# A change to a kernel

A Trainium2 kernel in raw Bass. Each change is traced through the code before it is run; then its result is given, and at the end why.

## The inputs

From the reference program:

~~~python
kernel_name = 'mk_gnn_resnorm_d4_gnn_r32_6cab62'
~~~

The reference program's inputs, by name, type and shape:

~~~text
x: float32 [3125, 16]
src: int32 [103125]
dst: int32 [103125]
edge_attr_16: float32 [103125, 16]
edge_type_8: int32 [103125]
edge_type_90: int32 [103125]
edge_weight: float32 [103125]
L0_gnn_weight: float32 [16]
L0_gnn_self_loop_weight: float32 []
L1_gnn_W_l: float32 [16, 16]
L1_gnn_b_l: float32 [16]
L1_gnn_W_r: float32 [16, 16]
L2_gnn_edge_emb: float32 [8, 256]
L2_gnn_w_ih: float32 [48, 16]
L2_gnn_w_hh: float32 [48, 16]
L2_gnn_b_ih: float32 [48]
L2_gnn_b_hh: float32 [48]
L3_gnn_Ws: float32 [16, 16]
L3_gnn_Wa: float32 [1, 48]
L3_gnn_weight: float32 [30, 16, 16]
L3_gnn_w_comp: float32 [90, 30]
~~~

## The kernel

This version passes the check below. Parts that the changes do not touch are left out, as marked.

~~~python
import concourse.bass as bass
from concourse import mybir
from contextlib import ExitStack
NODES, EDGES, D = 3125, 103125, 16
P = 128
HI = -(-NODES // P)
GROUPS = 5
BLOCKS = HI // GROUPS
SPAN = BLOCKS * P
PADDED = HI * P
TILES = -(-EDGES // P)
T = 13
FULL = EDGES // (P * T) * T
TAIL = EDGES - FULL * P
BATCHES = TILES // T
TURNS = BATCHES // 2
TYPES, RELS, BASES = 8, 90, 30
PARTS = 3
ROW3 = D + 1
CUT = 30
COLS = [PARTS * D + 1, PARTS * D, PARTS * D, PARTS * 2 * D]
STRIDE = [256, 256, 256, 512]
BANKS = [3, 3, 3, 5]
STAGES = 8
EPS = 1e-5
BY_DMA = [5, 5, 7, 7]
PICKS = [T - n for n in BY_DMA]
PICKED = max(PICKS)
TYPED = max(PICKS[2:])
BY_ACT = [12, 10, T, T]
PICK_BANKS = [2, 2, 1, 1]
PICK_STEP = [128, 128, 80, 80]
CODES = [1, 1, 2, 2]
GD = GROUPS * D
STEP2 = -(-NODES * 2 * P * T // EDGES)
STEP1 = STEP2 // 2
MARGIN = (P - STEP1) // 2
SPREAD = MARGIN + PADDED + 1
class Steps:
    def __init__(self, sem):
        self.sem, self.base, self.at, self.turn = sem, 0, 0, None
    def mark(self, ins):
        ins.then_inc(self.sem, 1)
        self.at += 1
    def value(self):
        return self.base + self.at + (0 if self.turn is None else self.turn)
def gnn_kernel(nc, a, tables, out):
    fp32, bf16, fp16, i32 = mybir.dt.float32, mybir.dt.bfloat16, mybir.dt.float16, mybir.dt.int32
    ALU, ACT, AX = mybir.AluOpType, mybir.ActivationFunctionType, mybir.AxisListType
    assert BATCHES * T == TILES and TURNS * 2 == BATCHES and BLOCKS * GROUPS == HI
    with ExitStack() as ctx:
        def sb(name, shape, dt=fp32):
            return ctx.enter_context(nc.sbuf_tensor(name, shape, dt))
        def sem(name):
            return ctx.enter_context(nc.semaphore(name))
        rows = [sb(f"row_number{k}", [P, TILES]) for k in range(3)]
        code = sb("code", [P, TILES])
# ... lines 58 to 67 left out
        own_codes = sb("own_codes", [P, 2, T])
# ... lines 69 to 86 left out
        at = (PICKED + 2 * TYPED) * P
        type_lookup = moving[:, 1, at:at + 2 * TYPED * P].rearrange("p (q e) -> p q e", q=2)
        at += 2 * TYPED * P
        distance = moving[:, 1, at:at + T * P]
        gates = moving[:, 0, 0:2 * HI * 4 * D].bitcast(fp32).rearrange("p (h c) -> p h c", h=HI)
        type_f = [moving[:].rearrange("p q c -> p (q c)")[:, 2 * k * TILES:2 * (k + 1) * TILES].bitcast(fp32) for k in range(2)]
        source_x = sb("source_x", [P, TYPED, D])
        source_tmp = sb("source_tmp", [P, TYPED, D])
        type_raw = [sb("emb_rows", [TYPES, D * D]), sb("wrel_by_rel", [RELS, D * D])]
        type_rest = sb("type_rest", [RELS, D * D])
        type_parts = [sb("emb_parts", [TYPES, PARTS, D * D], bf16), sb("wrel_parts", [RELS, PARTS, D * D], bf16)]
        spread = sb("spread", [P, SPREAD])
        xparts = sb("xparts", [P, BLOCKS, PARTS, GD], bf16)
        fold = sb("fold", [COLS[0], D + 1])
        block_code = sb("block_code", [P, GROUPS])
        bounds = sb("bounds", [P, 2])
        ones = sb("ones", [P, 1])
# ... lines 104 to 140 left out
        wrel_rows = sb("wrel_rows", [RELS, D * D])
        wrel = sb("wrel", [D, RELS, ROW3])
# ... lines 143 to 148 left out
        sums = ctx.enter_context(nc.psum_tensor("sums", [P, 5 * 512], fp32))
        nodes = ctx.enter_context(nc.psum_tensor("nodes", [P, 3, 512], fp32))
        cleared = sem("cleared")
        loaded = {n: sem(f"loaded_{n}") for n in ("dst", "src", "w", "types", "attr", "weights")}
# ... lines 153 to 174 left out
        wrel_out = sem("wrel_out")
        wrel_saved = sem("wrel_saved")
        wrel_loaded = sem("wrel_loaded")
# ... lines 178 to 196 left out
        by_rel_loaded = sem("by_rel_loaded")
# ... lines 198 to 209 left out
        def sums_of(layer):
            return sums[:, 0:BLOCKS * STRIDE[layer]].rearrange("p (j c) -> p j c", j=BLOCKS)
        def by_group(t):
            return t.rearrange("p (a j) d -> p j a d", j=BLOCKS)
        def part_of(layer, lo):
            c = COLS[layer]
            return sums_of(layer)[:, :, 0:GROUPS * c].rearrange("p j (a c) -> p j a c", a=GROUPS)[:, :, :, lo:lo + D]
        x = cat[:, :, 0:D]
        XPOSE = -(-HI // 4)
        GATES = -(-HI // 8)
# ... lines 220 to 225 left out
        def picked_rows(layer, q):
            at, n, step = 512 * PICK_BANKS[layer] * q, PICKS[layer], PICK_STEP[layer]
            return sums[:, at:at + n * step].rearrange("p (t c) -> p t c", t=n)[:, :, 0:GD]
        matrices = sums[:, 1024:1024 + TYPED * D * D]
        def lookup_of(layer):
            return lookup if layer < 2 else lookup_typed
        def windows_of(layer):
            return near_onehot if layer < 2 else near_onehot32
        def near_width(layer):
            return (COLS[0], COLS[1], D, 2 * D)[layer]
        def message32(layer, q):
            d = near_width(layer)
            return parts[:, q, 0:2 * T * d].bitcast(fp32).rearrange("p (t d) -> p t d", t=T)
        def window_sums(q, c):
            return nodes[0:c, q, 0:P]
        def folded(h, d):
            at = 512 * (h // T) + d * (h % T) if d == 2 * D else d * h
            return sums[:, at:at + d]
        def bank(name):
            return nodes[:, fill_no[name] % 3, :]
        def four(g):
            return range(4 * g, min(4 * g + 4, HI))
        block = ctx.enter_context(nc.Block())
        @block.sync
        def _(sp):
            def load_edges(tile, name, s, width=1):
                sp.dma_start(tile[:, 0:FULL * width], a[name]).then_inc(s, 16)
                whole = TAIL // T
                sp.dma_start(tile[0:whole, FULL * width:TILES * width],
                             a[name + "_tail"][0:whole * T * width].rearrange("(p t) -> p t", p=whole)).then_inc(s, 16)
                sp.dma_start(tile[whole:whole + 1, FULL * width:(FULL + TAIL - whole * T) * width],
                             a[name + "_tail"][whole * T * width:TAIL * width].rearrange("(p t) -> p t", p=1)).then_inc(s, 16)
# ... lines 258 to 264 left out
            w = [(l0_w[:], a["L0_gnn_weight"].partition_broadcast(P)),
                 (l0_self[:], a["L0_gnn_self_loop_weight"].partition_broadcast(P)),
                 (l1_w[0:D, :], a["W_rT"]), (l1_w[D:2 * D, :], a["W_lT"]),
                 (l1_b[:], a["L1_gnn_b_l"].partition_broadcast(P)),
                 (emb[:], a["L2_gnn_edge_embT"]),
                 (gate_w[0:D, 0:2 * D], a["w_hhT"][:, 0:2 * D]), (gate_w[0:D, 3 * D:4 * D], a["w_hhT"][:, 2 * D:3 * D]),
                 (gate_w[D:2 * D, 0:3 * D], a["w_ihT"]),
                 (b_ih[:], a["L2_gnn_b_ih"].partition_broadcast(P)), (b_hh[:], a["L2_gnn_b_hh"].partition_broadcast(P)),
                 (type_raw[0][:], a["L2_gnn_edge_emb"]),
                 (ws[:], a["L3_gnn_Ws"]), (waT[:], a["WaT"]), (compT[:], a["w_compT"]), (bases[:], a["bases"])]
            for dst, src in w:
                sp.dma_start(dst, src).then_inc(loaded["weights"], 16)
            load_edges(edge_i["type8"], "edge_type_8", loaded["types"])
            load_edges(edge_i["type90"], "edge_type_90", loaded["types"])
            load_edges(attr[:].rearrange("p t d -> p (t d)"), "edge_attr_16", loaded["attr"], D)
            sp.wait_ge(wrel_out, 1)
            sp.dma_start(tables["wrel"].rearrange("(i r o) -> r i o", i=D, r=RELS),
                         wrel_rows[:].rearrange("r (i o) -> r i o", i=D)).then_inc(wrel_saved, 16)
            sp.wait_ge(wrel_saved, 16)
            sp.dma_start(wrel[:, :, 0:D], tables["wrel"].rearrange("(r i o) -> i r o", r=RELS, i=D)).then_inc(wrel_loaded, 16)
            sp.dma_start(type_raw[1][:], tables["wrel"].rearrange("(r c) -> r c", r=RELS)).then_inc(by_rel_loaded, 16)
            whole = TILES // P
            for k in range(3):
                sp.wait_ge(codesT_part, 2 * (k + 1))
                codes = tables["codes"][k * TILES * P:(k + 1) * TILES * P].rearrange("(t p) -> t p", p=P)
                sp.dma_start(codes[0:whole * P, :].rearrange("(c t) p -> t c p", t=P), codesT[:, k, 0:whole, :]).then_inc(codesT_saved, 16)
                sp.dma_start(codes[whole * P:TILES, :], codesT[0:TILES - whole * P, k, whole, :]).then_inc(codesT_saved, 16)
# ... lines 292 to 295 left out
            def send_codes(layer):
                n = PICKS[layer] * P
                def send(b, q):
                    at = b * (T * P) + BY_DMA[layer] * P
                    sp.dma_start(code_all[:, q, 0:n], tables["codes"][bass.ds(at, n)].partition_broadcast(P)).then_inc(code_all_ready[q], 16)
                    if CODES[layer] == 2:
                        at = at + (layer - 1) * TILES * P
                        sp.dma_start(type_all[:, q, 0:n], tables["codes"][bass.ds(at, n)].partition_broadcast(P)).then_inc(code_all_ready[q], 16)
                if layer:
                    sp.wait_ge(lookup_ready, layer * BATCHES)
                send(0, 0)
                send(1, 1)
                with sp.Fori(0, TURNS - 1) as i:
                    for q in range(2):
                        sp.wait_ge(lookup_ready, i * 2 + (layer * BATCHES + q + 1))
                        send(i * 2 + 2 + q, q)
            with sp.If_eq(is_far, 0):
                send_codes(0)
            sp.wait_ge(cat_ready, 1)
            sp.dma_start(tables["rows1"].rearrange("(h p) d -> p h d", p=P), x).then_inc(table1_saved, 16)
            with sp.If_eq(is_far, 0):
                send_codes(1)
            sp.wait_ge(wrel_ready, 1)
            sp.dma_start(tables["wrel_split"].rearrange("i (k c) -> i k c", k=PARTS), wrel_split).then_inc(wrel_parked, 16)
            sp.wait_ge(wrel_parked, 16)
            sp.wait_ge(table_staged, 1)
            sp.dma_start(tables["rows2"].rearrange("(h p t) d -> p h (t d)", p=P, t=TYPES), table2).then_inc(table2_saved, 16)
            with sp.If_eq(is_far, 0):
                send_codes(2)
            sp.wait_ge(cat_ready, 4)
            split = tables["wrel_split"].rearrange("i (k c) -> i k c", k=PARTS)
            for k in range(PARTS):
                for part in range(2):
                    at = (part * PARTS + k) * D
                    sp.dma_start(w_parts12[at:at + D, :], split[:, part, :]).then_inc(wrel_stacked, 16)
                sp.dma_start(w_part3[k * D:(k + 1) * D, :], split[:, 2, :]).then_inc(wrel_stacked, 16)
            rows3 = tables["rows3"].rearrange("(h p r) d -> h p (r d)", p=P, r=RELS)
# ... lines 333 to 343 left out
        def _(pool):
            nc.gpsimd.iota(count_i[:], pattern=[[1, BLOCKS * P]], base=0, channel_multiplier=0).then_inc(iota_done, 1)
            nc.gpsimd.iota(diff[:], pattern=[[1, P]], base=0, channel_multiplier=-1,
                           allow_small_or_imprecise_dtypes=True).then_inc(iota_done, 1)
            nc.gpsimd.iota(starts, pattern=[[STEP2, TURNS], [STEP1, 2], [0, T]], base=-MARGIN,
                           channel_multiplier=0).then_inc(starts_done, 1)
            pool.wait_ge(far_ready, 1)
            is_far = pool.alloc_register("is_far_pool")
            pool.reg_load(is_far, far[0:1, 0:1])
            def gather(layer, tiles, near):
                table = (a["x"], tables["rows1"], tables["rows2"], tables["rows3"])[layer]
                width = ROW3 if layer == 3 else D
# ... lines 356 to 378 left out
        def _(act):
            def evacuate(name, dst, src, done, value):
                act.wait_ge(filled, fill_no[name] + 1)
                nc.scalar.copy(dst, src).then_inc(done, 1)
                act.wait_ge(done, value)
                act.sem_inc(emptied[fill_no[name] % 3], 1)
            def transpose_out(step, rows, base):
                for g in range(XPOSE):
                    n = 128 * len(four(g))
                    evacuate(f"{step}_xpose{g}", catT[0:rows, 512 * g:512 * g + n],
                             bank(f"{step}_xpose{g}")[0:rows, 0:n], catT_ready, base + g + 1)
            near = Steps(near_act_step)
            def near_feed(layer):
                numbers = rows[max(0, layer - 1)]
                def fill(b, q):
                    near.mark(nc.scalar.copy(row_ring[:, q, :], numbers[:, bass.ds(b * T, T)]))
                    near.mark(nc.scalar.copy(code_ring[:, q, :], code[:, bass.ds(b * T, T)]))
                    act.wait_ge(near.sem, near.value())
                    act.sem_inc(ring_ready, 1)
                def windows(b, q):
                    act.wait_ge(added, b + (layer * BATCHES + 1))
                    n = BY_ACT[layer]
                    for t in range(n):
                        last = nc.scalar.activation(distance[:, t * P:(t + 1) * P], count[:, 0:P], ACT.Abs,
                                                    bias=code_ring[:, q, t:t + 1], scale=-1.0)
                    near.mark(last)
                    act.wait_ge(near.sem, near.value())
                    nc.scalar.activation(windows_of(layer)[:, q, 0:n, :].rearrange("p t c -> p (t c)"), distance[:, 0:n * P], ACT.Relu,
                                         bias=1.0, scale=-1.0).then_inc(windows_ready, 1)
# ... lines 408 to 421 left out
            def feed(layer):
                with act.If_eq(is_far, 0):
                    near_feed(layer)
                with act.Else():
                    far_feed(layer)
            def far_feed(layer):
                numbers = rows[max(0, layer - 1)]
                with act.Fori(0, TURNS) as i:
                    for q in range(2):
                        act.wait_ge(taken, i * 2 + (layer * BATCHES + q + 1))
                        nc.scalar.copy(row_ring[:, q, :], numbers[:, bass.ds(i * (2 * T) + q * T, T)]).then_inc(act_step, 1)
                        nc.scalar.copy(code_ring[:, q, :], code[:, bass.ds(i * (2 * T) + q * T, T)]).then_inc(act_step, 1)
                        act.wait_ge(act_step, i * 4 + (layer * 2 * BATCHES + 2 * q + 2))
                        act.sem_inc(ring_ready, 1)
            def root(k):
                act.wait_ge(var_ready, k)
                nc.scalar.activation(var[:], var[:], ACT.Sqrt, bias=eps[:], scale=1.0 / D).then_inc(std_ready, 1)
            evacuate("wrel", wrel_rows[:], bank("wrel")[0:RELS, 0:D * D], wrel_out, 1)
            def codes_out(k):
                last, n = TILES % P, -(-TILES // P) - 5
                evacuate(f"codes{k}_0", codesT[:, k, 0:4, :].rearrange("t c p -> t (c p)"), bank(f"codes{k}_0"), codesT_part, 2 * k + 1)
                b = bank(f"codes{k}_1")
                act.wait_ge(filled, fill_no[f"codes{k}_1"] + 1)
                nc.scalar.copy(codesT[:, k, 4:4 + n, :].rearrange("t c p -> t (c p)"), b[:, 0:n * P])
                nc.scalar.copy(codesT[0:last, k, 4 + n, :], b[0:last, n * P:(n + 1) * P]).then_inc(codesT_part, 1)
                act.wait_ge(codesT_part, 2 * k + 2)
                act.sem_inc(emptied[fill_no[f"codes{k}_1"] % 3], 1)
# ... lines 449 to 489 left out
        def _(dve):
            step = Steps(dve_step)
            def link(ins):
                step.mark(ins)
                dve.wait_ge(step.sem, step.value())
            V = nc.vector
            for n in ("src", "type8", "type90"):
# ... lines 497 to 515 left out
            link(V.tensor_copy(fold[:, D:D + 1], ident[0:COLS[0], COLS[0] - 1:COLS[0]]))
            dve.wait_ge(loaded["dst"], 48)
            link(V.tensor_copy(dst_f, edge_i["dst"]))
            dve.wait_ge(starts_done, 1)
# ... lines 520 to 525 left out
            def split_by_span(f, group, rest):
                link(V.tensor_scalar(group, f, float(SPAN), None, ALU.is_ge))
                for k in range(2, GROUPS):
                    link(V.scalar_tensor_tensor(group, f, float(SPAN * k), group, ALU.is_ge, ALU.add))
                link(V.scalar_tensor_tensor(rest, group, -float(SPAN), f, ALU.mult, ALU.add))
            dve.wait_ge(loaded["src"], 48)
            link(V.tensor_copy(rows[0][:], edge_i["src"]))
            split_by_span(rows[0][:], src_a, src_code)
            dve.sem_inc(edges_ready[2], 1)
            split_by_span(dst_f, dst_a, code[:])
            def empty(name, ins_of):
                dve.wait_ge(filled, fill_no[name] + 1)
                link(ins_of(bank(name)))
                dve.sem_inc(emptied[fill_no[name] % 3], 1)
# ... lines 540 to 552 left out
            dve.sem_inc(edges_ready[0], 1)
            dve.wait_ge(loaded["types"], 96)
            V.scalar_tensor_tensor(rows[1][:], rows[0][:], float(TYPES), edge_i["type8"], ALU.mult, ALU.add)
            link(V.scalar_tensor_tensor(rows[2][:], rows[0][:], float(RELS), edge_i["type90"], ALU.mult, ALU.add))
            dve.sem_inc(edges_ready[1], 1)
            V.tensor_copy(type_f[0], edge_i["type8"])
            link(V.tensor_copy(type_f[1], edge_i["type90"]))
            dve.sem_inc(types_ready, 1)
            dve.wait_ge(loaded["weights"], 16 * 16)
            link(V.tensor_copy(wa_wide[:], waT[:].unsqueeze(2).to_broadcast([D, 3, P])))
            dve.sem_inc(wide_ready, 1)
            V.tensor_tensor(gate_b[:, 0:2 * D], b_ih[:, 0:2 * D], b_hh[:, 0:2 * D], ALU.add)
            V.tensor_copy(gate_b[:, 2 * D:3 * D], b_ih[:, 2 * D:3 * D])
            link(V.tensor_copy(gate_b[:, 3 * D:4 * D], b_hh[:, 2 * D:3 * D]))
            empty("score_w", lambda b: V.tensor_copy(score_w[:], b[0:D, 0:1]))
            empty("score_wide", lambda b: V.tensor_copy(score_wide[:].rearrange("p k d -> p (k d)"), b[:, 0:3 * D]))
            dve.wait_ge(by_rel_loaded, 16)
            for k, n in enumerate((TYPES, RELS)):
                raw = type_raw[k][:] if k == 0 else type_raw[k][:].rearrange("r (i o) -> r o i", i=D)
                left = type_rest[0:n, :]
                if k == 1:
                    left = left.rearrange("r (o i) -> r o i", i=D)
                part = [type_parts[k][:, m, :] if k == 0 else type_parts[k][:, m, :].rearrange("r (o i) -> r o i", i=D)
                        for m in range(PARTS)]
                link(V.tensor_copy(part[0], raw))
                link(V.tensor_tensor(left, raw, part[0], ALU.subtract))
                link(V.tensor_copy(part[1], left))
                link(V.tensor_tensor(part[2], left, part[1], ALU.subtract))
            dve.wait_ge(filled, fill_no["codes2_1"] + 1)
            dve.wait_ge(loaded["attr"], 48)
            dve.wait_ge(loaded["w"], 48)
            dve.wait_ge(x_loaded, 32)
            dve.sem_inc(taken, 2)
            dve.sem_inc(picked_taken, 2)
            dve.sem_inc(matrices_taken, 1)
            dve.sem_inc(window_taken, 2)
            def tiles_of(b, lo=0, hi=T):
                return bass.ds(b * T + lo, hi - lo)
            def own_score_product(b):
                return V.tensor_tensor(attr_tmp[:], attr[:, tiles_of(b), :],
                                       score_wide[:, 1, :].unsqueeze(1).to_broadcast([P, T, D]), ALU.mult)
            def own_score_sum(b):
                return V.tensor_reduce(attr_score[:, tiles_of(b)], attr_tmp[:], AX.X, ALU.add)
            def cut_message(layer, b, q, wait_rows, step, between, done):
                gap = [0]
                def link(ins):
                    step.mark(ins)
                    value = step.value()
                    between(gap[0])
                    gap[0] += 1
                    dve.wait_ge(step.sem, value)
                c, d = COLS[layer], 2 * D if layer == 3 else D
                par = parts[:, q, 0:T * c].rearrange("p (t c) -> p t c", t=T)
# ... lines 606 to 628 left out
            def count_column():
                for q in range(2):
                    V.memset(parts[:, q, 0:T * COLS[0]].rearrange("p (t c) -> p t c", t=T)[:, :, COLS[0] - 1], 1.0)
            def loop_of(step, turns, body):
                step.base, step.at = step.base + step.at, 0
                kind, layer = body.layer_kind
                probe = marks_of[body.layer_kind] + (2 if kind == "near" and BY_ACT[layer] < T else 0)
                with dve.Fori(0, turns) as i:
                    step.turn = i * probe
                    body(i)
                assert step.at == probe, (body.layer_kind, step.at)
                step.base, step.at, step.turn = step.base + turns * probe, 0, None
            def far_scatter(layer):
                c = COLS[layer]
                def turn(i):
                    for q in range(2):
                        b = i * 2 + q
                        now = b + (layer * BATCHES + 1)
                        dve.wait_ge(ring_ready, now)
                        dve.wait_ge(added, now)
                        for t in range(T):
                            V.tensor_scalar(onehot[:, q, t, :], count[:], code_ring[:, q, t:t + 1], None, ALU.is_equal)
                        par = cut_message(layer, b, q,
                                          lambda: dve.wait_ge(gathered[layer][q], i * (16 * T) + 16 * T), away,
                                          lambda n: None, None)
                        V.tensor_tensor(moving[:, q, 0:T * GROUPS * c].rearrange("p (t a c) -> p t a c", t=T, a=GROUPS),
                                        par.unsqueeze(2).to_broadcast([P, T, GROUPS, c]),
                                        in_group[:, tiles_of(b), :].unsqueeze(3).to_broadcast([P, T, GROUPS, c]),
                                        ALU.mult).then_inc(moving_ready, 1)
                if layer == 0:
                    count_column()
                turn.layer_kind = ("far", layer)
                loop_of(away, TURNS, turn)
                dve.wait_ge(sums_ready, layer + 1)
                step_ = away
                d = 2 * D if layer == 3 else D
                def link(ins):
                    step_.mark(ins)
                    dve.wait_ge(step_.sem, step_.value())
                for dst, lo in ((agg, 0), (agg2, D))[:2 if layer == 3 else 1]:
                    link(V.tensor_copy(by_group(dst[:]), part_of(layer, lo)))
                    for k in range(1, PARTS):
                        link(V.tensor_tensor(by_group(dst[:]), by_group(dst[:]), part_of(layer, lo + k * d), ALU.add))
                if layer == 0:
                    counts = sums_of(0)[:, :, 0:GROUPS * COLS[0]].rearrange("p j (a c) -> p j a c", a=GROUPS)[:, :, :, COLS[0] - 1]
                    link(V.tensor_copy(inv_count[:].rearrange("p (a j) -> p j a", j=BLOCKS), counts))
                dve.sem_inc(sums_taken, 1)
            def near_scatter(layer):
                c, by_dma, n = near_width(layer), BY_DMA[layer], PICKS[layer]
                per_load = 16 * CODES[layer]
                loads = sum(16 * k * TURNS for k in CODES[:layer])
                types = (TYPES, RELS)[layer - 2]
                lookups = BLOCKS + CODES[layer] - 1
                by_act = BY_ACT[layer]
                source, source_t = source_x[:, 0:min(n, TYPED), :], source_tmp[:, 0:min(n, TYPED), :]
                prod = product[:, 0:n * D * D] if layer >= 2 else None
                mats = matrices[:, 0:n * D * D] if layer >= 2 else None
                gaps = {0: 6, 1: 5, 2: 6, 3: 5}[layer]
                def link(ins):
                    near.mark(ins)
                    dve.wait_ge(near.sem, near.value())
                def look_up(b, q, turn, lo=0, hi=lookups):
                    if lo == 0 and hi:
                        dve.wait_ge(code_all_ready[q], turn * per_load + (loads + per_load))
                    for k in range(lo, hi):
                        if k < BLOCKS:
                            last = V.tensor_scalar(lookup_of(layer)[:, q, k, 0:n * P], code_all[:, q, 0:n * P],
                                                   block_code[:, k:k + 1], None, ALU.is_equal)
                        else:
                            last = V.tensor_scalar(type_lookup[0:types, q, 0:n * P], type_all[0:types, q, 0:n * P],
                                                   block_code[0:types, 0:1], None, ALU.is_equal)
                        if k == lookups - 1:
                            last.then_inc(lookup_ready, 1)
                def send(b, q, turn, following):
                    def some(k):
                        for t in range(by_act + k * (T - by_act) // gaps, by_act + (k + 1) * (T - by_act) // gaps):
                            V.tensor_scalar(near_onehot[:, q, t, :], count[:, 0:P], own_codes[:, q, t:t + 1], None, ALU.is_equal)
                        if following:
                            look_up(b + 2, q, turn + 1, -(-k * lookups // gaps), -(-(k + 1) * lookups // gaps))
                    def link(ins, k):
                        near.mark(ins)
                        value = near.value()
                        if k is not None:
                            some(k)
                        dve.wait_ge(near.sem, value)
                    now = b + (layer * BATCHES + 1)
                    if by_act < T:
                        link(V.tensor_copy(own_codes[:, q, by_act:T], code[:, tiles_of(b, by_act)]), None)
                    dve.wait_ge(picked, now)
                    mask = masked[:, 0:n * GD]
                    V.tensor_tensor(mask.rearrange("p (t a d) -> p t a d", t=n, a=GROUPS),
                                    picked_rows(layer, q).rearrange("p t (a d) -> p t a d", a=GROUPS),
                                    in_group[:, tiles_of(b, by_dma), :].unsqueeze(3).to_broadcast([P, n, GROUPS, D]),
                                    ALU.mult).then_inc(picked_taken, 1)
                    some(0)
                    dve.wait_ge(picked_taken, now + 2)
                    row = gathered_rows[:, q, by_dma:T, 0:D] if layer < 2 else source
                    link(V.tensor_reduce(row, mask.rearrange("p (t a d) -> p t d a", t=n, a=GROUPS), AX.X, ALU.add), 1)
                    used = 2
                    if layer >= 2:
                        if layer == 3:
                            near.mark(V.tensor_tensor(source_t, source,
                                                      score_wide[:, 0, :].unsqueeze(1).to_broadcast([P, n, D]), ALU.mult))
                        dve.wait_ge(matrices_ready, b + ((layer - 2) * BATCHES + 1))
                        V.tensor_tensor(prod.rearrange("p (t o i) -> p t o i", t=n, o=D),
                                        mats.rearrange("p (t o i) -> p t o i", t=n, o=D),
                                        source.unsqueeze(2).to_broadcast([P, n, D, D]), ALU.mult).then_inc(matrices_taken, 1)
                        some(2)
                        dve.wait_ge(matrices_taken, b + ((layer - 2) * BATCHES + 2))
                        if layer == 3:
                            near.mark(V.tensor_reduce(gathered_rows[:, q, by_dma:T, D], source_t, AX.X, ALU.add))
                        msg = message32(layer, q)
                        link(V.tensor_reduce(msg[:, by_dma:T, 0:D],
                                             prod.rearrange("p (t o i) -> p t o i", t=n, o=D), AX.X, ALU.add), 3)
                        if layer == 2:
                            link(own_score_product(b), 4)
                            near.mark(own_score_sum(b))
                        dve.wait_ge(gathered[layer][q], turn * (16 * by_dma) + 16 * by_dma)
                        if layer == 3:
                            near.mark(V.tensor_tensor(score[:], gathered_rows[:, q, :, D], attr_score[:, tiles_of(b)], ALU.add))
                        link(V.tensor_copy(msg[:, 0:by_dma, 0:D], gathered_rows[:, q, 0:by_dma, 0:D]), gaps - 1)
                        dve.sem_inc(taken, 1)
                        if layer == 2:
                            dve.sem_inc(moving_ready, 1)
                        else:
                            V.tensor_tensor(msg[:, :, D:2 * D], msg[:, :, 0:D], score[:].unsqueeze(2).to_broadcast([P, T, D]),
                                            ALU.mult).then_inc(moving_ready, 1)
                        return
                    cut_message(layer, b, q, lambda: dve.wait_ge(gathered[layer][q], turn * (16 * by_dma) + 16 * by_dma), near,
                                lambda k: some(used + k), moving_ready)
                def add_window(b, q, turn):
                    dve.wait_ge(added, b + (layer * BATCHES + 3))
                    at = bass.ds(turn * STEP2 + q * STEP1, P)
                    V.tensor_tensor(spread[0:c, at], spread[0:c, at], window_sums(q, c), ALU.add).then_inc(window_taken, 1)
# ... lines 763 to 776 left out
                def turn(i):
                    for q in range(2):
                        add_window(i * 2 + q, q, i)
                        send(i * 2 + 2 + q, q, i + 1, True)
# ... lines 781 to 805 left out
            def scatter(layer):
                with dve.If_eq(is_far, 0):
                    near_scatter(layer)
                with dve.Else():
                    far_scatter(layer)
            def wide(t, n=D):
                return t.unsqueeze(1).to_broadcast([P, HI, n])
            def each(t):
                return t.unsqueeze(2).to_broadcast([P, HI, D])
            def norm(layer, ready):
                link(V.tensor_reduce(mean[:], y[:], AX.X, ALU.add))
                link(V.tensor_scalar(mean[:], mean[:], 1.0 / D, None, ALU.mult))
                link(V.tensor_tensor(y[:], y[:], each(mean[:]), ALU.subtract))
                link(V.tensor_tensor(square[:], y[:], y[:], ALU.mult))
                V.tensor_reduce(var[:], square[:], AX.X, ALU.add).then_inc(var_ready, 1)
                dve.wait_ge(std_ready, layer + 1)
                link(V.reciprocal(mean[:], var[:]))
                link(V.tensor_tensor(x, y[:], each(mean[:]), ALU.mult))
                if ready:
                    dve.sem_inc(cat_ready, 1)
# ... lines 826 to 832 left out
            link(V.tensor_tensor(y[:], agg[:], x, ALU.add))
            norm(0, 1)
            scatter(1)
            link(V.tensor_tensor(cat[:, :, D:2 * D], agg[:], each(inv_count[:]), ALU.mult))
            dve.sem_inc(cat_ready, 1)
            link(V.tensor_tensor(agg[:], x, wide(l1_b[:]), ALU.add))
            empty("l1_linear", lambda b: V.tensor_tensor(y[:].rearrange("p h d -> p (h d)"), b[:, 0:HI * D],
                                                         agg[:].rearrange("p h d -> p (h d)"), ALU.add))
            norm(1, 3)
            dve.wait_ge(wrel_loaded, 16)
            link(V.tensor_copy(wrel[:, :, D:ROW3], score_w[:].unsqueeze(1).to_broadcast([D, RELS, 1])))
            whole = wrel[:].rearrange("i r o -> i (r o)")
            link(V.tensor_copy(wrel_split[:, 0, :], whole))
            link(V.tensor_tensor(whole, whole, wrel_split[:, 0, :], ALU.subtract))
# ... lines 847 to 897 left out
        def _(pe):
            def start(name):
                n = fill_no[name]
                if n >= 3:
                    pe.wait_ge(emptied[n % 3], n // 3)
                return bank(name)
            def transpose(step, rows):
                for g in range(XPOSE):
                    b = start(f"{step}_xpose{g}")
                    for k, h in enumerate(four(g)):
                        last = nc.tensor.transpose(b[0:rows, k * P:(k + 1) * P], cat[:, h, 0:rows], ident[:])
                    last.then_inc(filled, 1)
            def far_scatter(layer):
                c = COLS[layer]
                for b in range(BANKS[layer]):
                    nc.tensor.matmul(sums[:, 512 * b:512 * b + 512], zeros[:, 0:P], zeros[:], start=True, stop=False)
                with pe.Fori(0, TURNS) as i:
                    for q in range(2):
                        pe.wait_ge(moving_ready, i * 2 + (layer * BATCHES + q + 1))
                        mov = moving[:, q, 0:T * GROUPS * c].rearrange("p (t c) -> p t c", t=T)
                        for t in range(T):
                            for j in range(BLOCKS):
                                last = nc.tensor.matmul(sums_of(layer)[:, j, 0:GROUPS * c], onehot[:, q, t, j * P:(j + 1) * P],
                                                        mov[:, t, :], start=False, stop=False, skip_group_check=True)
                        last.then_inc(added, 1)
                for b in range(BANKS[layer]):
                    last = nc.tensor.matmul(sums[:, 512 * b:512 * b + 512], zeros[:, 0:P], zeros[:], start=False, stop=True)
                last.then_inc(sums_ready, 1)
            def near_scatter(layer):
                c, n = near_width(layer), PICKS[layer]
                def pick(b, q):
                    pe.wait_ge(lookup_ready, b + (layer * BATCHES + 1))
                    pe.wait_ge(picked_taken, b + (layer * BATCHES + 1))
                    for t in range(n):
                        for j in range(BLOCKS):
                            for k in range(PARTS):
                                last = nc.tensor.matmul(picked_rows(layer, q)[:, t, :], lookup_of(layer)[:, q, j, t * P:(t + 1) * P], xparts[:, j, k, :],
                                                        start=j == 0 and k == 0, stop=j == BLOCKS - 1 and k == PARTS - 1)
                    last.then_inc(picked, 1)
                def pick_matrices(b, q):
                    if layer < 2:
                        return
                    types = (TYPES, RELS)[layer - 2]
                    pe.wait_ge(matrices_taken, b + ((layer - 2) * BATCHES + 1))
                    for t in range(n):
                        for k in range(PARTS):
                            last = nc.tensor.matmul(matrices[:, t * D * D:(t + 1) * D * D], type_lookup[0:types, q, t * P:(t + 1) * P],
                                                    type_parts[layer - 2][:, k, :], start=k == 0, stop=k == PARTS - 1)
                    last.then_inc(matrices_ready, 1)
                def add(b, q):
                    pe.wait_ge(windows_ready, b + (layer * BATCHES + 1))
                    pe.wait_ge(window_taken, b + (layer * BATCHES + 1))
                    pe.wait_ge(moving_ready, b + (layer * BATCHES + 1))
                    for t in range(T):
                        msg = parts[:, q, t * c:(t + 1) * c] if layer < 2 else message32(layer, q)[:, t, :]
                        last = nc.tensor.matmul(window_sums(q, c), msg, windows_of(layer)[:, q, t, :],
                                                start=t == 0, stop=t == T - 1)
                    last.then_inc(added, 1)
# ... lines 956 to 975 left out
            def scatter(layer):
                if layer:
                    pe.wait_ge(sums_taken, layer)
                with pe.If_eq(is_far, 0):
                    near_scatter(layer)
                with pe.Else():
                    far_scatter(layer)
            pe.wait_ge(const_done, 1)
            pe.sem_inc(added, 2)
            pe.wait_ge(loaded["weights"], 16 * 16)
            nc.tensor.matmul(start("wrel")[0:RELS, 0:D * D], compT[:], bases[:].rearrange("b i o -> b (i o)"),
                             start=True, stop=True).then_inc(filled, 1)
            pe.wait_ge(bounds_ready, 1)
            nc.tensor.matmul(start("bounds")[0:1, 0:1], bounds[:, 1:2], ones[:], start=True, stop=True).then_inc(filled, 1)
            def codes(k, numbers):
                for g in range(2):
                    b = start(f"codes{k}_{g}")
                    for m, t in enumerate(range(4 * g * P, min(4 * (g + 1) * P, TILES), P)):
                        n = min(P, TILES - t)
                        last = nc.tensor.transpose(b[0:n, m * P:(m + 1) * P], numbers[:, t:t + n], ident[:])
                    last.then_inc(filled, 1)
            pe.wait_ge(edges_ready[2], 1)
            codes(0, src_code)
            nc.tensor.matmul(start("score_w")[0:D, 0:1], ws[:], waT[:, 0:1], start=True, stop=True).then_inc(filled, 1)
            b = start("score_wide")
            pe.wait_ge(wide_ready, 1)
# ... lines 1002 to 1045 left out
            pe.wait_ge(catT_ready, 4 * XPOSE)
            pe.wait_ge(wrel_stacked, 16 * 3 * PARTS)
            for h in range(HI):
                for c in range(3):
# ... lines 1050 to 1053 left out
                    nc.tensor.matmul(b[:, 0:CUT * ROW3], x_splitT[0:PARTS * D, h * P:(h + 1) * P], w_part3[:, cols],
                                     start=False, stop=True).then_inc(filled, 1)
            scatter(3)
def kernel(**inputs):
# ... lines 1058 to 1063 left out
    def give(name, x):
        x = _np.ascontiguousarray(x)
        arrays[f"in_{name}"] = x
        given[name] = nc.dram_tensor(f"in_{name}", x.shape, _mybir.dt.from_np(x.dtype), kind="ExternalInput").ap()
# ... lines 1068 to 1085 left out
    tables = {
        "wrel": nc.dram_tensor("wrel_flat", (RELS * D * D,), f32).ap(),
        "codes": nc.dram_tensor("edge_codes", (3 * TILES * P,), _mybir.dt.float16).ap(),
        "wrel_split": nc.dram_tensor("wrel_split_bf16", (D, PARTS * RELS * ROW3), _mybir.dt.bfloat16).ap(),
        "rows1": nc.dram_tensor("rows1", (PADDED, D), f32).ap(),
        "rows2": nc.dram_tensor("rows2", (PADDED * TYPES, D), f32).ap(),
        "rows3": nc.dram_tensor("rows3", (PADDED * RELS, ROW3), f32).ap(),
    }
    out = nc.dram_tensor("out_0", (NODES, D), f32, kind="ExternalOutput").ap()
# ... lines 1095 to 1098 left out
~~~

## The check

Each version is built for the chip and then run in the instruction-level simulator with its race detector on. The run must end, and the outputs must be finite and agree with the reference within bounds. A version can fail by a data race, a semaphore race, a deadlock, NaN or inf, wrong values, a read of memory that it has not written, or a refusal by the build. The simulator fills memory that was never written with NaN and refuses most reads of bytes that still belong to an earlier tile.

## Change 1, to the kernel above

~~~diff
--- before.py
+++ after.py
@@ -92,9 +92,12 @@
         type_f = [moving[:].rearrange("p q c -> p (q c)")[:, 2 * k * TILES:2 * (k + 1) * TILES].bitcast(fp32) for k in range(2)]
         source_x = sb("source_x", [P, TYPED, D])
         source_tmp = sb("source_tmp", [P, TYPED, D])
-        type_raw = [sb("emb_rows", [TYPES, D * D]), sb("wrel_by_rel", [RELS, D * D])]
+        type_raw = [sb("emb_rows", [PARTS * TYPES, D * D]), sb("wrel_by_rel", [RELS, D * D])]
         type_rest = sb("type_rest", [RELS, D * D])
-        type_parts = [sb("emb_parts", [TYPES, PARTS, D * D], bf16), sb("wrel_parts", [RELS, PARTS, D * D], bf16)]
+        type_parts = [sb("emb_parts", [PARTS * TYPES, PARTS, D * D], bf16), sb("wrel_parts", [RELS, PARTS, D * D], bf16)]
+        emb_stack = sb("emb_stack", [PARTS * TYPES, D * D], bf16)
+        type_code = sb("type_code", [P, 1])
+        own_part = sb("own_part", [P, PARTS])
         spread = sb("spread", [P, SPREAD])
         xparts = sb("xparts", [P, BLOCKS, PARTS, GD], bf16)
         fold = sb("fold", [COLS[0], D + 1])
@@ -270,19 +273,13 @@
                  (gate_w[0:D, 0:2 * D], a["w_hhT"][:, 0:2 * D]), (gate_w[0:D, 3 * D:4 * D], a["w_hhT"][:, 2 * D:3 * D]),
                  (gate_w[D:2 * D, 0:3 * D], a["w_ihT"]),
                  (b_ih[:], a["L2_gnn_b_ih"].partition_broadcast(P)), (b_hh[:], a["L2_gnn_b_hh"].partition_broadcast(P)),
-                 (type_raw[0][:], a["L2_gnn_edge_emb"]),
+                 *[(type_raw[0][k * TYPES:(k + 1) * TYPES, :], a["L2_gnn_edge_emb"]) for k in range(PARTS)],
                  (ws[:], a["L3_gnn_Ws"]), (waT[:], a["WaT"]), (compT[:], a["w_compT"]), (bases[:], a["bases"])]
             for dst, src in w:
                 sp.dma_start(dst, src).then_inc(loaded["weights"], 16)
             load_edges(edge_i["type8"], "edge_type_8", loaded["types"])
             load_edges(edge_i["type90"], "edge_type_90", loaded["types"])
             load_edges(attr[:].rearrange("p t d -> p (t d)"), "edge_attr_16", loaded["attr"], D)
-            sp.wait_ge(wrel_out, 1)
-            sp.dma_start(tables["wrel"].rearrange("(i r o) -> r i o", i=D, r=RELS),
-                         wrel_rows[:].rearrange("r (i o) -> r i o", i=D)).then_inc(wrel_saved, 16)
-            sp.wait_ge(wrel_saved, 16)
-            sp.dma_start(wrel[:, :, 0:D], tables["wrel"].rearrange("(r i o) -> i r o", r=RELS, i=D)).then_inc(wrel_loaded, 16)
-            sp.dma_start(type_raw[1][:], tables["wrel"].rearrange("(r c) -> r c", r=RELS)).then_inc(by_rel_loaded, 16)
             whole = TILES // P
             for k in range(3):
                 sp.wait_ge(codesT_part, 2 * (k + 1))
@@ -311,6 +308,12 @@
                         send(i * 2 + 2 + q, q)
             with sp.If_eq(is_far, 0):
                 send_codes(0)
+            sp.wait_ge(wrel_out, 1)
+            sp.dma_start(tables["wrel"].rearrange("(i r o) -> r i o", i=D, r=RELS),
+                         wrel_rows[:].rearrange("r (i o) -> r i o", i=D)).then_inc(wrel_saved, 16)
+            sp.wait_ge(wrel_saved, 16)
+            sp.dma_start(wrel[:, :, 0:D], tables["wrel"].rearrange("(r i o) -> i r o", r=RELS, i=D)).then_inc(wrel_loaded, 16)
+            sp.dma_start(type_raw[1][:], tables["wrel"].rearrange("(r c) -> r c", r=RELS)).then_inc(by_rel_loaded, 16)
             sp.wait_ge(cat_ready, 1)
             sp.dma_start(tables["rows1"].rearrange("(h p) d -> p h d", p=P), x).then_inc(table1_saved, 16)
             with sp.If_eq(is_far, 0):
@@ -558,7 +561,14 @@
             V.tensor_copy(type_f[0], edge_i["type8"])
             link(V.tensor_copy(type_f[1], edge_i["type90"]))
             dve.sem_inc(types_ready, 1)
-            dve.wait_ge(loaded["weights"], 16 * 16)
+            part_no = own_part[:, 0:1]
+            link(V.tensor_scalar(own_part[:, 1:2], block_code[:, 0:1], float(TYPES), None, ALU.is_ge))
+            link(V.tensor_scalar(own_part[:, 2:3], block_code[:, 0:1], float(2 * TYPES), None, ALU.is_ge))
+            link(V.tensor_tensor(part_no, own_part[:, 1:2], own_part[:, 2:3], ALU.add))
+            V.scalar_tensor_tensor(type_code[:], part_no, -float(TYPES), block_code[:, 0:1], ALU.mult, ALU.add)
+            link(V.tensor_tensor(own_part[:, 1:2], own_part[:, 1:2], own_part[:, 2:3], ALU.subtract))
+            link(V.tensor_scalar(part_no, part_no, 0.0, None, ALU.is_equal))
+            dve.wait_ge(loaded["weights"], 16 * 18)
             link(V.tensor_copy(wa_wide[:], waT[:].unsqueeze(2).to_broadcast([D, 3, P])))
             dve.sem_inc(wide_ready, 1)
             V.tensor_tensor(gate_b[:, 0:2 * D], b_ih[:, 0:2 * D], b_hh[:, 0:2 * D], ALU.add)
@@ -566,18 +576,6 @@
             link(V.tensor_copy(gate_b[:, 3 * D:4 * D], b_hh[:, 2 * D:3 * D]))
             empty("score_w", lambda b: V.tensor_copy(score_w[:], b[0:D, 0:1]))
             empty("score_wide", lambda b: V.tensor_copy(score_wide[:].rearrange("p k d -> p (k d)"), b[:, 0:3 * D]))
-            dve.wait_ge(by_rel_loaded, 16)
-            for k, n in enumerate((TYPES, RELS)):
-                raw = type_raw[k][:] if k == 0 else type_raw[k][:].rearrange("r (i o) -> r o i", i=D)
-                left = type_rest[0:n, :]
-                if k == 1:
-                    left = left.rearrange("r (o i) -> r o i", i=D)
-                part = [type_parts[k][:, m, :] if k == 0 else type_parts[k][:, m, :].rearrange("r (o i) -> r o i", i=D)
-                        for m in range(PARTS)]
-                link(V.tensor_copy(part[0], raw))
-                link(V.tensor_tensor(left, raw, part[0], ALU.subtract))
-                link(V.tensor_copy(part[1], left))
-                link(V.tensor_tensor(part[2], left, part[1], ALU.subtract))
             dve.wait_ge(filled, fill_no["codes2_1"] + 1)
             dve.wait_ge(loaded["attr"], 48)
             dve.wait_ge(loaded["w"], 48)
@@ -677,7 +675,7 @@
                 c, by_dma, n = near_width(layer), BY_DMA[layer], PICKS[layer]
                 per_load = 16 * CODES[layer]
                 loads = sum(16 * k * TURNS for k in CODES[:layer])
-                types = (TYPES, RELS)[layer - 2]
+                types = (PARTS * TYPES, RELS)[layer - 2]
                 lookups = BLOCKS + CODES[layer] - 1
                 by_act = BY_ACT[layer]
                 source, source_t = source_x[:, 0:min(n, TYPED), :], source_tmp[:, 0:min(n, TYPED), :]
@@ -696,7 +694,7 @@
                                                    block_code[:, k:k + 1], None, ALU.is_equal)
                         else:
                             last = V.tensor_scalar(type_lookup[0:types, q, 0:n * P], type_all[0:types, q, 0:n * P],
-                                                   block_code[0:types, 0:1], None, ALU.is_equal)
+                                                   (type_code if layer == 2 else block_code)[0:types, 0:1], None, ALU.is_equal)
                         if k == lookups - 1:
                             last.then_inc(lookup_ready, 1)
                 def send(b, q, turn, following):
@@ -708,18 +706,20 @@
                     def link(ins, k):
                         near.mark(ins)
                         value = near.value()
-                        if k is not None:
-                            some(k)
+                        some(k)
                         dve.wait_ge(near.sem, value)
                     now = b + (layer * BATCHES + 1)
                     if by_act < T:
-                        link(V.tensor_copy(own_codes[:, q, by_act:T], code[:, tiles_of(b, by_act)]), None)
+                        near.mark(V.tensor_copy(own_codes[:, q, by_act:T], code[:, tiles_of(b, by_act)]))
+                    copied = near.value()
                     dve.wait_ge(picked, now)
                     mask = masked[:, 0:n * GD]
                     V.tensor_tensor(mask.rearrange("p (t a d) -> p t a d", t=n, a=GROUPS),
                                     picked_rows(layer, q).rearrange("p t (a d) -> p t a d", a=GROUPS),
                                     in_group[:, tiles_of(b, by_dma), :].unsqueeze(3).to_broadcast([P, n, GROUPS, D]),
                                     ALU.mult).then_inc(picked_taken, 1)
+                    if by_act < T:
+                        dve.wait_ge(near.sem, copied)
                     some(0)
                     dve.wait_ge(picked_taken, now + 2)
                     row = gathered_rows[:, q, by_dma:T, 0:D] if layer < 2 else source
@@ -836,6 +836,23 @@
             link(V.tensor_tensor(cat[:, :, D:2 * D], agg[:], each(inv_count[:]), ALU.mult))
             dve.sem_inc(cat_ready, 1)
             link(V.tensor_tensor(agg[:], x, wide(l1_b[:]), ALU.add))
+            dve.wait_ge(by_rel_loaded, 16)
+            for k, n in enumerate((PARTS * TYPES, RELS)):
+                raw = type_raw[k][:] if k == 0 else type_raw[k][:].rearrange("r (i o) -> r o i", i=D)
+                left = type_rest[0:n, :]
+                if k == 1:
+                    left = left.rearrange("r (o i) -> r o i", i=D)
+                part = [type_parts[k][:, m, :] if k == 0 else type_parts[k][:, m, :].rearrange("r (o i) -> r o i", i=D)
+                        for m in range(PARTS)]
+                link(V.tensor_copy(part[0], raw))
+                link(V.tensor_tensor(left, raw, part[0], ALU.subtract))
+                link(V.tensor_copy(part[1], left))
+                link(V.tensor_tensor(part[2], left, part[1], ALU.subtract))
+            link(V.tensor_scalar(type_rest[0:PARTS * TYPES, :], type_parts[0][:, 0, :], own_part[0:PARTS * TYPES, 0:1], None, ALU.mult))
+            for m in range(1, PARTS):
+                to = type_rest[0:PARTS * TYPES, :] if m < PARTS - 1 else emb_stack[:]
+                link(V.scalar_tensor_tensor(to, type_parts[0][:, m, :], own_part[0:PARTS * TYPES, m:m + 1],
+                                            type_rest[0:PARTS * TYPES, :], ALU.mult, ALU.add))
             empty("l1_linear", lambda b: V.tensor_tensor(y[:].rearrange("p h d -> p (h d)"), b[:, 0:HI * D],
                                                          agg[:].rearrange("p h d -> p (h d)"), ALU.add))
             norm(1, 3)
@@ -937,12 +954,16 @@
                 def pick_matrices(b, q):
                     if layer < 2:
                         return
-                    types = (TYPES, RELS)[layer - 2]
                     pe.wait_ge(matrices_taken, b + ((layer - 2) * BATCHES + 1))
                     for t in range(n):
+                        if layer == 2:
+                            last = nc.tensor.matmul(matrices[:, t * D * D:(t + 1) * D * D],
+                                                    type_lookup[0:PARTS * TYPES, q, t * P:(t + 1) * P], emb_stack[:],
+                                                    start=True, stop=True)
+                            continue
                         for k in range(PARTS):
-                            last = nc.tensor.matmul(matrices[:, t * D * D:(t + 1) * D * D], type_lookup[0:types, q, t * P:(t + 1) * P],
-                                                    type_parts[layer - 2][:, k, :], start=k == 0, stop=k == PARTS - 1)
+                            last = nc.tensor.matmul(matrices[:, t * D * D:(t + 1) * D * D], type_lookup[0:RELS, q, t * P:(t + 1) * P],
+                                                    type_parts[1][:, k, :], start=k == 0, stop=k == PARTS - 1)
                     last.then_inc(matrices_ready, 1)
                 def add(b, q):
                     pe.wait_ge(windows_ready, b + (layer * BATCHES + 1))
@@ -982,7 +1003,7 @@
                     far_scatter(layer)
             pe.wait_ge(const_done, 1)
             pe.sem_inc(added, 2)
-            pe.wait_ge(loaded["weights"], 16 * 16)
+            pe.wait_ge(loaded["weights"], 16 * 18)
             nc.tensor.matmul(start("wrel")[0:RELS, 0:D * D], compT[:], bases[:].rearrange("b i o -> b (i o)"),
                              start=True, stop=True).then_inc(filled, 1)
             pe.wait_ge(bounds_ready, 1)
~~~

### Trace

1. Hunks in order.
 - `emb_rows` and `emb_parts` go from 8 to 24 partitions. New: `emb_stack` (bf16, 512 B a partition), `type_code` (4 B), `own_part` (12 B).
 - The SP weight list loads the embedding three times, at partitions 0, 8 and 16 of `type_raw[0]`. The five wrel lines leave this place.
 - Those lines reappear after `send_codes(0)` and before `wait_ge(cat_ready, 1)`.
 - DVE computes `own_part` and `type_code`; the weights wait becomes 16*18.
 - The split block with `wait_ge(by_rel_loaded, 16)` is removed before scatter(0).
 - `types` becomes 24 for layer 2; the layer 2 type compare uses `type_code`.
 - In `send`, the `own_codes` copy is marked, and its wait moves behind the mask product.
 - The split block is reinserted after scatter(1), with three instructions that form `emb_stack`.
 - PE `pick_matrices` uses one K=24 matmul per tile in layer 2. The PE weights wait becomes 16*18.

2. Weights count. The old list holds l0_w, l0_self, two l1_w, l1_b, emb, three gate_w, b_ih, b_hh, type_raw, ws, waT, compT and bases: 16. The new list holds 18, and 18*16 = 288 is what both printed waits ask. The three loads fill rows 0-7, 8-15 and 16-23, which is all of the 24-row tile. A DMA may start at partition 8.

3. The constants. `block_code[:, 0:1]` was compared with type numbers on row r, so it holds the partition number p. At p=3: flags 0 and 0, `part_no` 0, `type_code` 3. At p=11: flags 1 and 0, `part_no` 1, code 3. At p=23: flags 1 and 1, `part_no` 2, code 7. Then column 1 becomes 1-1=0 at p=23 and stays 1 at p=11, and column 0 becomes `part_no == 0`. The columns are the indicators of parts 0, 1 and 2.

4. Does `type_code`, written without a link, read `part_no` before it is overwritten? The subtraction after it is linked, and only then comes the `is_equal` that overwrites `part_no`. The VectorE queue is strict FIFO, as the Trainium skill's TensorE page states. The same skill warns in "The DRAIN you can't avoid" that a same-engine read after write needs a semaphore or an intervening op. Here each producer of a value read next is linked: column 1, column 2, `part_no`, then the subtraction. `type_code` is first read in layer 2, hundreds of waited instructions later. The writer of `block_code` is in left-out lines. No printed line between this point and the layer 0 look-up writes it, so the write most likely precedes this point, though that is not shown.

5. Can the SP move close a cycle? Before: wrel, codes, send_codes(0). After: codes, send_codes(0), wrel, `cat_ready`. `send_codes(0)` needs `lookup_ready` from DVE's near_scatter(0). If DVE still waited for `by_rel_loaded` before scatter(0), the two would block each other, but that wait is removed there. It now stands after scatter(1) and the second `cat_ready`. By then SP has passed send_codes(0), `wrel_out` (ACT's first printed evacuation) and the wrel loads, none of which needs DVE beyond layer 0. The later `wait_ge(wrel_loaded, 16)` on DVE is met by the same block. In the far branch SP skips the sends and goes straight to it.

6. Did the removed wait protect anything else? It covered the read of `type_raw[1]`, and that read moved with it. The codes DMAs came after it on SP, so it gave no order for `codesT`. `wrel`, `wrel_rows` and `type_raw[1]` are separate `sb` allocations, so the later DMA writes hit no view of `moving`. The DRAM write to `tables["wrel"]` is still followed by `wait_ge(wrel_saved, 16)` before both reads.

7. Does PE read `type_parts` or `emb_stack` too early, now that they are written after scatter(1)? `matrices_taken` is raised to 1 before scatter(0), so PE's wait for value 1 in layer 2 batch 0 gives no order. `lookup_ready` gives the order: `pick` waits for 2*BATCHES + 1. That increment sits on the type look-up of near_scatter(2), issued after the linked write of `emb_stack`. The call order of `pick` and `pick_matrices` is left out, but `pick_matrices` also reads `type_lookup` from that same look-up, so the order was already needed. Layer 3's `type_parts[1]` is ordered likewise.

8. Forming the stack. For k=0, `type_rest[0:24]` and parts 0 to 2 are filled, each linked; k=1 then reuses `type_rest[0:90]`. Afterwards `type_rest[0:24]` = part0*own0, then part1*own1 + rest, then `emb_stack` = part2*own2 + rest. Row 3 gives part 0 of type 3, row 11 part 1, row 19 part 2. Only one term is nonzero and it is a bf16 value, so rounding to bf16 loses nothing. All operands start at partition 0 in SBUF, and both scalar slices are [24, 1] fp32.

9. Layer 2 look-up and matmul. `type_all` is broadcast to all P partitions, so rows 8 to 23 are written. `type_lookup` columns are already used to row 89 in layer 3. An edge of type 3 sets rows 3, 11 and 19, and the product sums three parts in fp32, as the three matmuls did. n=6 outputs of 256 columns fill sums 1024 to 2559, two per bank, with none crossing. Each has start and stop set, so a second `start` in a bank clears bits while no group is open; the PSUM page says only the bits are cleared, not the data.

10. Is `type_lookup` overwritten while PE reads it? With lookups 6 and gaps 6, chunk k holds look-up k, and the type one is k=5. `some(5)` comes after `wait_ge(matrices_ready, ...)` for the same batch, so PE is done with slot q.

11. The delayed wait in `send`. `by_act < T` holds for layers 0 (12) and 1 (10). `copied` is taken right after the mark, at the value of that mark. The mask product neither reads `own_codes` nor marks `near`. `wait_ge(near.sem, copied)` stands before `some(0)`, and so before every reader. The next mark is the reduce after it, so no later increment can satisfy the wait. The mark count per turn stays 2, so the `+ 2` in `probe` and its assertion hold. No remaining call of this `link` passes None.

12. `types` in near_scatter for layers 0 and 1 indexes -2 and -1 harmlessly. PE's local `types` has no printed use left. SBUF growth is about half a KiB, and no total can be formed.

13. Weighing. No fault was found in the printed lines. The riskiest new access is PE's read of `emb_stack`, now written after scatter(1) while `matrices_taken` is already open. It closes by `pe.wait_ge(lookup_ready, b + (layer * BATCHES + 1))`. What remains is the left-out lines: the writer of `block_code`, other waits on the weights, and the SBUF total. The forecast is a pass.

Verdict before the run: it passes the check (chance of passing: 88 in 100).

### Result

The version passed the check.

## Why change 1 passed

A near version failed with a semaphore race:

~~~text
SemaphoreRace: PE (I-4234) waits for semaphore $106 loaded_weights >= 256, which can be met by SP (I-64) (incremented it to 16), SP (I-65) (incremented it to 32), SP (I-66) (incremented it to 48), SP (I-67) (incremented it to 64), SP (I-68) (incremented it to 80), SP (I-69) (incremented it to 96), SP (I-70) (incremented it to 112), SP (I-71) (incremented it to 128), SP (I-72) (incremented it to 144), SP (I-73) (incremented it to 160), SP (I-74) (incremented it to 176), SP (I-75) (incremented it to 192), SP (I-76) (incremented it to 208), SP (I-77) (incremented it to 224), SP (I-78) (incremented it to 240), SP (I-79) (incremented it to 256) and also by SP (I-66) (incremented it to 48), SP (I- [cut]
~~~

From that version to this one:

~~~diff
--- before.py
+++ after.py
@@ -1004,5 +1004,5 @@
             pe.wait_ge(const_done, 1)
             pe.sem_inc(added, 2)
-            pe.wait_ge(loaded["weights"], 16 * 16)
+            pe.wait_ge(loaded["weights"], 16 * 18)
             nc.tensor.matmul(start("wrel")[0:RELS, 0:D * D], compT[:], bases[:].rearrange("b i o -> b (i o)"),
                              start=True, stop=True).then_inc(filled, 1)
~~~

The riskiest place is the shared count on `loaded["weights"]`. The embedding is now loaded three times, so SP issues 18 DMAs of 16 each, 288 in all. PE then reads `compT[:]` and `bases[:]`, the last two entries of the list, the 17th and 18th DMA. The line that keeps this right is `pe.wait_ge(loaded["weights"], 16 * 18)`: only all 18 completions can reach 288. DVE's wait carries the same number.

The near version differs in that one PE line, with `16 * 16`. Its message says the wait for `>= 256` can be met by SP (I-64) to SP (I-79), which are 16 increments, and also by a set starting at SP (I-66); the rest is cut. Any 16 of the 18 DMAs give 256, so the wait does not say which weights have landed. The rule comes from the message. The DMA page backs it: completion is not FIFO per issuing engine, and DMAs in flight on one semaphore can fill each other's counts. On a chip the near version's matmul could read `compT` or `bases` too early (not run). Before the change 16 DMAs gave exactly 256, so `16 * 16` was complete there.

The moved split block holds too: `lookup_ready` of layer 2 follows the linked write of `emb_stack`, and DVE no longer waits for `by_rel_loaded` before `scatter(0)`.

The trace in hindsight. The forecast was right. Step 2 decided it: it counted 16 old loads and 18 new ones and matched 288 to both printed waits. Steps 5 and 7 closed the two other real risks, the SP order against DVE's wait and PE's first read of `emb_stack`. Step 4 rested on left-out lines for the writer of `block_code`, and step 7 on the left-out call order of `pick` and `pick_matrices`. The pass settles for the simulator that `block_code` is written in time, that no other wait on the weights is wrong, and that the SBUF total fits.

To carry over. When a change adds DMAs to a group that shares one semaphore, recount the group and check that the wait on every engine asks for the full new total, unless the increments it leaves out are ordered after the wait or after the increments it counts. Otherwise a wait for the old total can be met by another subset of that size, and the data read next may be what is missing.
